# A change to a kernel

A Trainium2 kernel in raw Bass. Each change is traced through the code before it is run; then its result is given, and at the end why.

## The inputs

From the reference program:

~~~python
kernel_name = 'mk_seq_postln_d1_jaxref_r8_17b564'
~~~

The reference program's inputs, by name, type and shape:

~~~text
L0_attn_x: float32 [16, 512, 128]
L0_attn_Wz: float32 [128, 256]
L0_attn_Win: float32 [128, 648]
L0_attn_Wzg: float32 [256, 512]
L0_attn_Wout: float32 [512, 128]
L0_attn_dt_bias: float32 [8]
L0_attn_A_log: float32 [8]
L0_attn_D_param: float32 [8]
L0_ffn_P_w: float32 [64, 128]
L0_ffn_U1: float32 [12, 64]
L0_ffn_U2: float32 [12, 64]
L0_ffn_U3: float32 [12, 64]
L0_ffn_W1: float32 [12, 512, 128]
L0_ffn_W2: float32 [12, 128, 512]
L0_ffn_b2: float32 [12, 128]
~~~

## The kernel

This version passes the check below. Parts that the changes do not touch are left out, as marked.

~~~python
from contextlib import ExitStack
import numpy as np
import concourse.bass as bass
from concourse import mybir
F32 = mybir.dt.float32
F32R = mybir.dt.float32r
I32 = mybir.dt.int32
U32 = mybir.dt.uint32
ALU = mybir.AluOpType
ACT = mybir.ActivationFunctionType
AX = mybir.AxisListType
P = 128
D = 128
NB, T = 16, 512
NC = T // P
H, HD, NS = 8, 64, 64
NQ = H // 2
DI = H * HD
DZ = 2 * D
NK = DZ // P
E, TOPK = 12, 3
HID = 512
NH = HID // P
NG = E * D // T
EG = E // NG
# ... lines 26 to 32 stand in the diff
TT = GB * NC
WP = 2 * HID
ROUND = 1.5 * 2.0 ** 23
def tiles_of(g):
    return -(-((TOPK * GROUPS[g] * T + E * (P - 1)) // P) // 4) * 4
TG = max(tiles_of(g) for g in range(GR))
QUADS = [tiles_of(g) // 4 for g in range(GR)]
TILE0 = [sum(tiles_of(k) for k in range(g)) for g in range(GR + 1)]
XGL, HST, HBL, XPS, IDX, DWN, XQ = 2, 2, 2, 2, 3, 6, 2
# ... lines 42 to 62 left out
        self.before = [sum(counts[:u]) for u in range(len(counts) + 1)]
# ... lines 64 to 68 left out
def layer_program(nc, x, Wz, Win, Wzg, Wout, dt_bias, A_log, D_param, P_w, U1T, U2T, U3T, W1T, W2T, b2, out):
    ctx = ExitStack()
    with ctx:
        at = {}
        def sb(name, shape, dt=F32):
            at[name] = nc.sbuf_base
            return ctx.enter_context(nc.sbuf_tensor(name, shape, dt))
        def over(name, shape, dt, offset):
            return nc.alloc_sbuf_tensor_at(name, shape, dt, offset=offset)
# ... lines 78 to 84 left out
        wzg_hi, wzg_lo = sb("wzg_hi", [P, NK, DI], F32R), sb("wzg_lo", [P, NK, DI], F32R)
        wbdt = sb("wbdt", [P, NS + H])
        wout = sb("wout", [P, NQ, D])
        router = sb("router", [P, NR * E])
        b2_sb = sb("b2_sb", [E, D])
        ident4, upper = sb("ident4", [P, T]), sb("upper", [P, P])
        ident = ident4[:, 0:P]
# ... lines 92 to 96 left out
        x_in = sb("x_in", [P, NC, D])
# ... lines 98 to 102 left out
        Xd = sb("Xd", [P, NC, DI])
        Wt = sb("Wt", [P, 2, 2 * T])
        S, St = sb("S", [P, NC - 1, NQ * HD]), sb("St", [P, NQ * HD])
        ctd = sb("ctd", [P, 2, T - P])
        yt = sb("yt", [P, T])
        zg = sb("zg", [P, NQ, T])
        rates, BT = zg[:, NQ - 1, :], zg[0:NS, NQ - 2, :]
        pw, ut = zg[0:P_w.shape[0], 0, 0:D], zg[0:P_w.shape[0], 0, D:2 * D]
# ... lines 111 to 115 left out
        silu = Wt[:, 0, :].rearrange("p (k t) -> p k t", k=NK)
        pairs_f = Wt[:, 1, 0:DI]
# ... lines 118 to 146 stand in the diff
        rk, ixs = sb("rk", [P, TOPK, TT]), sb("ixs", [P, TOPK, TT], U32)
        wgt, pos_s = sb("wgt", [P, TOPK, TT]), sb("pos_s", [P, TOPK, TT])
# ... lines 149 to 151 left out
        tab_f, tab = sb("tab_f", [1, TG]), sb("tab", [1, 2, TG], I32)
        arena = sb("arena", [P, 8 * T])
        ring = arena[:, 0:4 * T].rearrange("p (r t) -> p r t", r=4)
        zeros = arena[:, 6 * T:8 * T]
        xgl = [arena[:, i * T:(i + 1) * T].rearrange("p (j d) -> p j d", j=4) for i in range(XGL)]
        hst = [arena[:, (2 + i) * T:(3 + i) * T] for i in range(HST)]
        hbl = [arena[:, (4 + i) * T:(5 + i) * T] for i in range(HBL)]
        acc = [arena[:, (6 + i) * T:(7 + i) * T].rearrange("p (c d) -> p c d", c=NC) for i in range(2)]
        acc_odd = sb("acc_odd", [P, D])
# ... lines 161 to 167 stand in the diff
        turn_bank = ctx.enter_context(nc.psum_tensor("turn_bank", [P, T], F32))
# ... lines 169 to 171 left out
        rb = ctx.enter_context(nc.psum_tensor("row_bank", [P, T], F32))
        prods = {}
        def product(name, n, step=1):
            prods[name] = Product(ctx.enter_context(nc.semaphore(name)), name, [n] * NB, step)
        def group_product(name, counts, step=1):
            prods[name] = Product(ctx.enter_context(nc.semaphore(name)), name, counts, step)
        for name, n in dict(
# ... lines 179 to 185 left out
            gelu=NC, ps_tg=NC, g_hi=NC, g_lo=NC, ps_y=NC * NG, comb=NC * (E + 1), ln2_v=7, ln2_s=2, o=1,
# ... lines 187 to 192 stand in the diff
            run_v=[n - 1 for n in GROUPS], ps_cnt=[1] * GR, pos_v=[12] * GR, pos=[1] * GR, tab_v=[3] * GR, tab=[1] * GR,
            scaled=[n * NC * TOPK for n in GROUPS], ps_tx=pairs_in, x_hi=pairs_in, x_lo=pairs_in, ps_h=tiles, h_out=tiles,
        ).items():
            group_product(name, counts)
        sems = {n: ctx.enter_context(nc.semaphore("set_" + n)) for n in
                ("mix_w", "win", "wbdt", "small", "decay_par", "ring0", "ring1", "ring2", "ring3",
                 "w_hi", "w_lo0", "w_lo1", "masks", "cast", "chain", "chain_d", "alog", "ps_r", "router", "pad", "zero_set", "zeroed",
                 "xgl0", "xgl1", "hst0", "hst1", "hbl0", "hbl1", "xps0", "xps1", "accl0", "accl1", "ost0", "ost1", "xst0")}
        waited = {}
        def wait(eng, name, b, k=None):
            p = prods[name]
            v = p.value(b, k)
            seen = waited.setdefault(id(eng), {})
            if v <= 0 or seen.get(name, 0) >= v:
                return
            seen[name] = v
            eng.wait_ge(p.sem, v)
        def landed(eng, name, n, size, each=1):
            if n < 0:
                return
            slot = f"{name}{n % size}"
            v = 16 * each * (n // size + 1)
            seen = waited.setdefault(id(eng), {})
            if seen.get(slot, 0) >= v:
                return
            seen[slot] = v
            eng.wait_ge(sems[slot], v)
        def alone(eng):
            eng.nop(nofuse=True)
        def sig(name, ins):
            p = prods[name]
            p.done += 1
            ins.then_inc(p.sem, p.step)
# ... lines 226 to 229 left out
        def mm3(ps, pairs, start=True, stop=True, before=lambda j: None):
            last = None
            n = len(pairs)
            for j, (s_hi, s_lo, m_hi, m_lo) in enumerate(pairs):
                before(j)
                nc.tensor.matmul(ps, s_hi, m_hi, start=start and j == 0, stop=False)
                nc.tensor.matmul(ps, s_hi, m_lo, start=False, stop=False)
                last = nc.tensor.matmul(ps, s_lo, m_hi, start=False, stop=stop and j == n - 1)
            return last
# ... lines 239 to 247 left out
        def bank_of(use):
            return xb[MIX_USE[use] % NX]
        tok = lambda c: slice(c * P, (c + 1) * P)
        PE, DVE, AC, PO, SP = nc.tensor, nc.vector, nc.scalar, nc.gpsimd, nc.sync
        NW = 2 * E
        CASTS = 9 + NC
        RING = 4
# ... lines 255 to 257 left out
        def w_tile(k):
            if k < E:
                return W1T[:, k, :], w1v[:, k, 0, :], w1v[:, k, 1, :], ring[:, k % RING, :]
# ... lines 261 to 266 stand in the diff
                SP.dma_start(st_win, Win[:, :]).then_inc(sems["win"], 16)
                SP.dma_start(st_wz, Wz[:, :]).then_inc(sems["mix_w"], 16)
                SP.dma_start(st_wzg, Wzg.rearrange("(k p) n -> p k n", p=P)).then_inc(sems["mix_w"], 16)
# ... lines 270 to 288 stand in the diff
                for m, v in ((ident4[:, :], 0.0), (upper[:, :], 1.0), (strict, 1.0)):
# ... lines 290 to 293 left out
                PO.memset(ctd[:, 0, 0:P], 0.0).then_inc(sems["masks"], 1)
# ... lines 295 to 319 left out
                DVE.wait_ge(sems["pad"], 1)
# ... lines 321 to 335 left out
                        DVE.tensor_tensor(lo, src, hi.bitcast(F32), ALU.subtract).then_inc(sems["cast"], 1)
# ... lines 337 to 343 left out
                DVE.tensor_tensor(wxd_lo[:, :], st_x, wxd_hi[:, :].bitcast(F32), ALU.subtract).then_inc(sems["cast"], 1)
                DVE.wait_ge(sems["masks"], 18)
                DVE.tensor_copy(strict_r[:, :], strict).then_inc(sems["cast"], 1)
                DVE.tensor_copy(pick[:, :], pick_f[:, :]).then_inc(sems["cast"], 1)
                DVE.tensor_copy(pairs[:, :], pairs_f).then_inc(sems["cast"], 1)
                DVE.tensor_copy(iota_e[:, :], iota_i[:, :]).then_inc(sems["cast"], 1)
                for c in range(NC):
                    DVE.tensor_copy(rows_s[:, tok(c)], ctd[:, 0, 0:P]).then_inc(sems["cast"], 1)
                DVE.wait_ge(sems["cast"], CASTS)
# ... lines 353 to 361 left out
        def router_product(eng):
            if eng is PE:
                PE.wait_ge(sems["small"], 16 * 6)
                PE.wait_ge(sems["pad"], 2)
                PE.matmul(rb[:, 0:NR * E], pw, ut[:, 0:NR * E], start=True, stop=True).then_inc(sems["ps_r"], 1)
            if eng is DVE:
                DVE.wait_ge(sems["ps_r"], 1)
                DVE.tensor_copy(router[:, :], rb[:, 0:NR * E]).then_inc(sems["router"], 1)
        def split_expert_weights(eng, ks):
            for k in ks:
                _, hi, lo, landing = w_tile(k)
# ... lines 373 to 388 stand in the diff
                ps = mix_bank(b, "xT")
# ... lines 390 to 392 left out
            if eng is AC:
                wait(AC, "ps_xT", b)
                wait(AC, "ps_yq", b - 1)
# ... lines 396 to 453 left out
        def mix_bc(eng, b):
# ... lines 455 to 458 left out
            if eng is AC:
                wait(AC, "ps_BC", b)
                wait(AC, "ps_G", b - 1)
                wait(AC, "ctd", b - 1)
# ... lines 463 to 465 left out
                sig("BC", AC.copy(CT[NS:2 * NS, :], bank_of("BC")[NS:2 * NS, :]))
# ... lines 467 to 473 stand in the diff
        def mix_z(eng, b):
            for k in range(NK):
# ... lines 476 to 480 left out
                if eng is AC:
                    wait(AC, "ps_z", b, k + 1)
                    wait(AC, "ps_yq", b - 1)
# ... lines 484 to 486 left out
                    sig("silu", DVE.scalar_tensor_tensor(silu[:, k, :], silu[:, k, :], 1.0, bank_of(f"z{k}")[:, :],
                                                         ALU.add, ALU.mult))
        def mix_silu_split(eng, b):
            for k in range(NK):
                if eng is AC:
                    wait(AC, "silu", b, k + 1)
                    wait(AC, "ps_yq", b - 1)
                    wait(AC, "state", b - 1)
# ... lines 495 to 503 stand in the diff
                if eng is PE:
                    ps = mix_bank(b, f"X{c}")
                    sig("ps_X", mm3(ps[:, :], [(xT_hi[:, tok(c)], xT_lo[:, tok(c)], wx_hi[:, :], wx_lo[:, :])]))
                if eng is DVE:
# ... lines 508 to 515 stand in the diff
                        delta[:, c, :].unsqueeze(2).to_broadcast([P, H, HD]), ALU.mult))
        def mix_zg(eng, b):
            for q in range(NQ):
                if eng is PE:
# ... lines 520 to 534 stand in the diff
        def inner(rows, sl):
            return rows[sl, :].rearrange("p (c t) -> p c t", c=NC)[:, :, 1:P]
        def mix_rates(eng, b):
# ... lines 538 to 579 left out
        def mix_scores(eng, b):
# ... lines 581 to 598 left out
# ... lines 599 to 609 stand in the diff
                        Xde[:, c, :].rearrange("p (h n) -> p h n", h=H), Xd[:, c, :].rearrange("p (h n) -> p h n", h=H),
                        ends[:, c * H:(c + 1) * H].unsqueeze(2).to_broadcast([P, H, HD]), ALU.mult))
        def mix_states(eng, b):
            N = NQ * HD
# ... lines 614 to 658 left out
        def mix_from_start(eng, b, q):
# ... lines 660 to 665 left out
# ... lines 666 to 672 stand in the diff
# ... lines 673 to 693 left out
            if eng is DVE:
                wait(DVE, "ps_yq", b, q + 1)
                wait(DVE, "zg", b, q + 1)
                sig("gated", DVE.tensor_tensor(zg[:, q, :], bank_of(f"y{q}")[:, :], zg[:, q, :], ALU.mult))
        def mix_out(eng, b):
            if eng is PE:
                wait(PE, "gated", b)
                ps = mix_bank(b, "out")
                for c in range(NC):
                    for q in range(NQ):
                        last = PE.matmul(ps[:, tok(c)], zg[:, q, tok(c)], wout[:, q, :], start=(q == 0), stop=(q == NQ - 1))
# ... lines 705 to 712 stand in the diff
# ... lines 713 to 744 left out
        def place(b):
            g = max(k for k in range(GR) if FIRST[k] <= b)
            return g, b - FIRST[g]
# ... lines 748 to 756 stand in the diff
                wait(PE, "x1", b)
                wait(PE, "xb", b - 1)
# ... lines 759 to 769 stand in the diff
            if eng is PE:
                wait(PE, "x1T", b)
                for c in range(NC):
                    last = PE.matmul(rb[:, c * P:c * P + NR * E], x1T[:, tok(c)], router[:, :], start=True, stop=True)
# ... lines 774 to 780 stand in the diff
# ... lines 781 to 784 left out
            if eng is DVE:
# ... lines 786 to 819 left out
# ... lines 820 to 826 stand in the diff
# ... lines 827 to 853 left out
                sig("rk", DVE.tensor_reduce(rk[:, :, s * NC:(s + 1) * NC], rk_e[:, :, :, :], AX.X, ALU.add))
# ... lines 855 to 863 left out
        def route_rows(eng, b):
            if eng is PE:
                wait(PE, "dwr", b)
                wait(PE, "rk", b)
                alone(PE)
                for c in range(NC):
                    last = PE.transpose(rb[0:DWROW, tok(c)], dwpad[:, c, :], ident[:, :])
                sig("ps_dwT", last)
            if eng is AC:
                wait(AC, "ps_dwT", b)
                sig("dwT", AC.copy(dwT[:, :], rb[0:DWROW, :]))
        def route_b2(eng, b):
# ... lines 876 to 881 left out
# ... lines 882 to 888 stand in the diff
        def positions(eng, g):
            b = FIRST[g + 1] - 1
            nt = GROUPS[g] * NC
            if eng is PE:
                wait(PE, "run", b)
                wait(PE, "xb", b)
# ... lines 895 to 922 left out
                sig("pos", DVE.tensor_tensor(idx[:, g % IDX, :, 0:nt], pos_s[:, :, 0:nt], rk[:, :, 0:nt], ALU.add))
# ... lines 924 to 929 left out
                sig("tab", DVE.tensor_scalar(tab[:, g % 2, :], tab_f[:, :], float(WP), None, ALU.mult))
        def gathered(eng, g):
            if g >= 0:
                for n in range(FIRST[g + 1] * NC - HBL, FIRST[g + 1] * NC):
# ... lines 934 to 946 stand in the diff
        def scale_x(eng, g, t):
            s = FIRST[g] * NC + t
            if eng is AC:
                if t == 0:
                    wait(AC, "x1", FIRST[g + 1] - 1)
# ... lines 952 to 958 stand in the diff
                if t == 0:
# ... lines 960 to 971 stand in the diff
            if eng is SP:
                if q == 0:
                    for s in range(FIRST[g + 1] * NC - XPS, FIRST[g + 1] * NC):
                        landed(SP, "xps", s, XPS, TOPK)
# ... lines 976 to 982 stand in the diff
                landed(PE, "xgl", n // 2, XGL)
                wait(PE, "x_lo", 0, n - 1)
                for j in range(2):
                    last = PE.transpose(tp[n % 2][:, tok(j)], xgl[n // 2 % XGL][:, 2 * (n % 2) + j, :], ident[:, :])
                sig("ps_tx", last)
        def split_slots(eng, g, p):
            n = 2 * sum(QUADS[:g]) + p
            hi, lo = xq_hi[:, n % XQ, :], xq_lo[:, n % XQ, :]
            if eng is AC:
# ... lines 992 to 994 left out
                else:
                    wait(AC, "ps_h", g - 1, 4 * QUADS[g - 1] + 2 * (p - XQ) + 2 if g else None)
# ... lines 997 to 1000 left out
        def expert_in(eng, g, j):
            n = 2 * sum(QUADS[:g]) + j // 2
# ... lines 1003 to 1008 stand in the diff
# ... lines 1009 to 1012 left out
        def evict_in(eng, g, j):
# ... lines 1014 to 1019 stand in the diff
            v = TILE0[g] + j
            if eng is SP:
                if j == 0:
                    gathered(SP, g - 2)
                wait(SP, "h_out", g, j + 1)
                SP.dma_start(hs[g % 2][j * P:(j + 1) * P, :], hst[v % HST]).then_inc(sems[f"hst{v % HST}"], 16)
        def gather_h(eng, g, t, k):
            n = FIRST[g] * NC + t
            if eng is PO:
# ... lines 1029 to 1031 left out
                if k == 0:
                    if n >= HBL:
# ... lines 1034 to 1040 stand in the diff
            if eng is AC:
                landed(AC, "hbl", n, HBL, TOPK)
                sig("gelu", AC.activation(hbl[n % HBL], hbl[n % HBL], ACT.Gelu))
# ... lines 1044 to 1046 left out
        def turn_hidden(eng, g, t):
            n = FIRST[g] * NC + t
            if eng is PE:
                wait(PE, "gelu", n // NC, n % NC + 1)
                combined(PE, n - 1, 1)
                for k in range(NH):
                    last = PE.transpose(yb[0][:, tok(k)], hbl[n % HBL][:, tok(k)], ident[:, :])
                sig("ps_tg", last)
        def split_hidden(eng, g, t):
            n = FIRST[g] * NC + t
            b, c = divmod(n, NC)
            if eng is AC:
                wait(AC, "ps_tg", b, c + 1)
                if n:
                    wait(AC, "ps_y", (n - 1) // NC, ((n - 1) % NC + 1) * NG)
                sig("g_hi", AC.copy(gt_hi[:, :], yb[0][:, :]))
            if eng is DVE:
                wait(DVE, "g_hi", b, c + 1)
                sig("g_lo", DVE.tensor_tensor(gt_lo[:, :], yb[0][:, :], gt_hi[:, :].bitcast(F32), ALU.subtract))
        def load_acc(eng, b):
            if eng is SP:
                if b == 0:
                    zeroed(SP)
                landed(SP, "ost", b - 2, 2)
                landed(SP, "xst", b, 1)
                SP.dma_start(acc[b % 2], xbs[b].rearrange("(c p) d -> p c d", p=P)).then_inc(sems[f"accl{b % 2}"], 16)
        def expert_out(eng, g, i):
            t, m = divmod(i, NG)
            n = FIRST[g] * NC + t
            b, c = divmod(n, NC)
# ... lines 1077 to 1082 stand in the diff
                                                        for k in range(NH)]))
        def combine(eng, g, i):
# ... lines 1085 to 1108 left out
        def finish_root(eng, b):
            if eng is AC:
                norm_stats(AC, b, "ln2", acc[b % 2])
        def finish(eng, b):
            norm_apply(eng, b, "ln2", acc[b % 2], acc[b % 2], "o", lambda: None)
            if eng is SP:
# ... lines 1115 to 1239 stand in the diff
            mix_X(eng, b, range(NC))
            router_product(eng)
# ... lines 1242 to 1284 stand in the diff
        block = ctx.enter_context(nc.Block())
# ... lines 1286 to 1311 left out
        U1T=lay(np.asarray(L0_ffn_U1).T), U2T=lay(np.asarray(L0_ffn_U2).T), U3T=lay(np.asarray(L0_ffn_U3).T),
        W1T=lay(np.asarray(L0_ffn_W1).transpose(2, 0, 1)),
        W2T=lay(w2.transpose(2, 0, 1).reshape(w2.shape[2], -1)),
        b2=lay(L0_ffn_b2),
# ... lines 1316 to 1322 left out
~~~

## The check

Each version is built for the chip and then run in the instruction-level simulator with its race detector on. The run must end, and the outputs must be finite and agree with the reference within bounds. A version can fail by a data race, a semaphore race, a deadlock, NaN or inf, wrong values, a read of memory that it has not written, or a refusal by the build. The simulator fills memory that was never written with NaN and refuses most reads of bytes that still belong to an earlier tile.

## Change 1, to the kernel above

~~~diff
--- before.py
+++ after.py
@@ -26,7 +26,7 @@
 NR = 3
 DTROW = 64
 DWROW = 32
-GROUPS = (2, 2, 2, 2, 2, 2, 2, 2)
+GROUPS = (1, 2, 2, 2, 2, 2, 2, 2, 1)
 GR = len(GROUPS)
 FIRST = tuple(sum(GROUPS[:g]) for g in range(GR + 1))
 GB = max(GROUPS)
@@ -118,29 +118,29 @@
         strict = Wt[:, 0, 0:P]
         Xde = Wt[:, :, :].rearrange("p a b -> p (a b)")[:, 0:(NC - 1) * DI].rearrange("p (c n) -> p c n", c=NC - 1)
         silu_hi = over("silu_hi", [P, NK, T], F32R, at["S"])
-        silu_lo = [over("silu_lo0", [P, T], F32R, at["ctd"])[:, :], over("silu_lo1", [P, T], F32R, at["yt"])[:, :]]
+        silu_lo = over("silu_lo", [P, NK, T], F32R, at["Wt"])
         x1g = sb("x1g", [P, GB, NC, D])
         x1T = yt[:, :]
         dwT = yt[0:DWROW, :]
-        flat_k = zg[:, 0, 0:TOPK * 2 * NC * E]
+        route_w = Wt[:, 1, :]
+        n_dw, n_mx, n_hot, n_rank = TOPK * 2 * NC * E, NC * NR * 8, TOPK * NC * NR * E, TOPK * NC * E
+        flat_k = route_w[:, 0:n_dw]
         dw_k = flat_k.rearrange("p (k r c e) -> p k r c e", k=TOPK, r=2, c=NC)
         lg = flat_k[:, 0:NC * NR * E].rearrange("p (g e) -> p g e", e=E)
         m01 = flat_k[:, 0:NC * E].rearrange("p (c e) -> p c e", e=E)
-        mx = zg[:, 0, TOPK * 2 * NC * E:TOPK * 2 * NC * E + NC * NR * 8].rearrange("p (g j) -> p g j", j=8)
+        mx = route_w[:, n_dw:n_dw + n_mx].rearrange("p (g j) -> p g j", j=8)
         ix = sb("ix", [P, NC * NR, 8], U32)
-        route_w = Wt[:, 1, :]
-        n_hot = TOPK * NC * NR * E
-        n_rank = TOPK * NC * E
-        hot = zg[:, 1, 0:n_hot].rearrange("p (k g e) -> p k g e", k=TOPK, e=E)
-        rk_e = route_w[:, n_hot:n_hot + n_rank].rearrange("p (k c e) -> p k c e", k=TOPK, c=NC)
-        pos_e = route_w[:, n_hot + n_rank:n_hot + n_rank + TOPK * TT * E].rearrange("p (k t e) -> p k t e", k=TOPK, t=TT)
-        tab_e = route_w[0:1, 0:TG * E].rearrange("p (j e) -> p j e", e=E)
+        route_c = ctd[:, :, :].rearrange("p a b -> p (a b)")
+        hot = route_c[:, 0:n_hot].rearrange("p (k g e) -> p k g e", k=TOPK, e=E)
+        rk_e = route_c[:, n_hot:n_hot + n_rank].rearrange("p (k c e) -> p k c e", k=TOPK, c=NC)
+        pos_e = route_c[:, 0:TOPK * TT * E].rearrange("p (k t e) -> p k t e", k=TOPK, t=TT)
+        tab_e = route_c[0:1, TOPK * TT * E:TOPK * TT * E + TG * E].rearrange("p (j e) -> p j e", e=E)
         em, wall = sb("em", [P, NC * NR, TOPK]), sb("wall", [P, TOPK, NC * NR])
         ssum, srec = sb("ssum", [P, NC * NR]), sb("srec", [P, NC * NR])
         dwpad = sb("dwpad", [P, NC, DWROW])
         dw2 = sb("dw2", [P, DWN, NC, E])
         M, run, run_new = sb("M", [P, NC, E]), sb("run", [P, E]), sb("run_new", [P, E])
-        xbuf = Xd[:, NC - 1, :].rearrange("p (c d) -> p c d", c=NC)
+        xbuf = yt[:, :].rearrange("p (c d) -> p c d", c=NC)
         st6, mv, nrm = sb("st6", [P, NC, 6]), sb("mv", [P, NC, 2]), sb("nrm", [P, 6, NC])
         st6o, mvo, nrmo = sb("st6o", [P, NC, 6]), sb("mvo", [P, NC, 2]), sb("nrmo", [P, 6, NC])
         norm_of = {"ln1": (st6, mv, nrm), "ln2": (st6o, mvo, nrmo)}
@@ -161,7 +161,7 @@
         xps = sb("xps", [P, XPS, TOPK, D])
         xq_hi, xq_lo = sb("xq_hi", [P, XQ, 2 * P], F32R), sb("xq_lo", [P, XQ, 2 * P], F32R)
         gt_hi, gt_lo = sb("gt_hi", [P, T], F32R), sb("gt_lo", [P, T], F32R)
-        xs = nc.dram_tensor("xs", (TG * P, D), F32, kind="Internal").ap()
+        xs = [nc.dram_tensor(f"xs{i}", (TG * P, D), F32, kind="Internal").ap() for i in range(2)]
         hs = [nc.dram_tensor(f"hs{i}", (TG * P, HID), F32, kind="Internal").ap() for i in range(2)]
         xbs = nc.dram_tensor("xbs", (NB, T, D), F32, kind="Internal").ap()
         xb = [ctx.enter_context(nc.psum_tensor(f"mix_bank{n}", [P, T], F32)) for n in range(NX)]
@@ -187,6 +187,7 @@
         ).items():
             product(name, n)
         product("x_in", 1, 16)
+        product("xr", 1, 16)
         pairs_in = [2 * sum(QUADS)]
         tiles = [tiles_of(g) for g in range(GR)]
         for name, counts in dict(
@@ -261,6 +262,12 @@
             kc, g = divmod(k - E, NG)
             cols = slice(g * T, (g + 1) * T)
             return W2T[kc * P:(kc + 1) * P, cols], w2_hi[:, kc, cols], w2_lo[:, kc, cols], ring[:, k % RING, :]
+        def load_expert_weights(k):
+            if k >= RING:
+                SP.wait_ge(sems["w_hi"], k - RING + 1)
+                SP.wait_ge(sems[f"w_lo{k % 2}"], (k - RING) // 2 + 1)
+                SP.wait_ge(sems[f"ring{k % RING}"], 16 * (k // RING))
+            SP.dma_start(ring[:, k % RING, :], w_tile(k)[0]).then_inc(sems[f"ring{k % RING}"], 16)
         def setup(eng):
             if eng is SP:
                 SP.dma_start(x_in[:, :, :], x[0].rearrange("(c p) d -> p c d", p=P)).then_inc(prods["x_in"].sem, 16)
@@ -270,19 +277,14 @@
                 SP.dma_start(bias_b[:, :], dt_bias.partition_broadcast(P)).then_inc(sems["decay_par"], 16)
                 SP.dma_start(neg_a[:, :], A_log.partition_broadcast(P)).then_inc(sems["decay_par"], 16)
                 SP.dma_start(d_b[:, :], D_param.partition_broadcast(P)).then_inc(sems["decay_par"], 16)
-                for k in range(NW):
-                    if k == RING:
-                        SP.dma_start(wout[:, :, :], Wout.rearrange("(q p) n -> p q n", p=P)).then_inc(sems["small"], 16)
-                        SP.dma_start(pw, P_w[:, :]).then_inc(sems["small"], 16)
-                        SP.wait_ge(sems["pad"], 2)
-                        for r, u in enumerate((U1T, U2T, U3T)):
-                            SP.dma_start(ut[:, r * E:(r + 1) * E], u[:, :]).then_inc(sems["small"], 16)
-                        SP.dma_start(b2_sb[:, :], b2[:, :]).then_inc(sems["small"], 16)
-                    if k >= RING:
-                        SP.wait_ge(sems["w_hi"], k - RING + 1)
-                        SP.wait_ge(sems[f"w_lo{k % 2}"], (k - RING) // 2 + 1)
-                        SP.wait_ge(sems[f"ring{k % RING}"], 16 * (k // RING))
-                    SP.dma_start(ring[:, k % RING, :], w_tile(k)[0]).then_inc(sems[f"ring{k % RING}"], 16)
+                SP.dma_start(wout[:, :, :], Wout.rearrange("(q p) n -> p q n", p=P)).then_inc(sems["small"], 16)
+                SP.dma_start(pw, P_w[:, :]).then_inc(sems["small"], 16)
+                SP.wait_ge(sems["pad"], 2)
+                for r, u in enumerate((U1T, U2T, U3T)):
+                    SP.dma_start(ut[:, r * E:(r + 1) * E], u[:, :]).then_inc(sems["small"], 16)
+                SP.dma_start(b2_sb[:, :], b2[:, :]).then_inc(sems["small"], 16)
+                for k in range(RING):
+                    load_expert_weights(k)
             if eng is PO:
                 PO.memset(wbdt[:, :], 0.0).then_inc(sems["pad"], 1)
                 PO.memset(ut, 0.0).then_inc(sems["pad"], 1)
@@ -373,16 +375,15 @@
                 if eng is AC:
                     AC.wait_ge(sems[f"ring{k % RING}"], 16 * (k // RING + 1))
                     AC.copy(hi, landing).then_inc(sems["w_hi"], 1)
+                if eng is SP and k + RING < NW:
+                    load_expert_weights(k + RING)
                 if eng is (PO, DVE)[k % 2]:
                     eng.wait_ge(sems["w_hi"], k + 1)
                     eng.tensor_tensor(lo, landing, hi.bitcast(F32), ALU.subtract).then_inc(sems[f"w_lo{k % 2}"], 1)
-        def expert_weights_ready(eng):
-            if eng in (PE, DVE, AC, SP, PO):
-                eng.wait_ge(sems["w_lo0"], NW // 2)
-                eng.wait_ge(sems["w_lo1"], NW // 2)
-                eng.wait_ge(sems["w_hi"], NW)
-            if eng is PE:
-                eng.wait_ge(sems["router"], 1)
+        def expert_weights_ready(eng, n):
+            eng.wait_ge(sems["w_lo0"], n // 2)
+            eng.wait_ge(sems["w_lo1"], n // 2)
+            eng.wait_ge(sems["w_hi"], n)
         def mix_x(eng, b):
             if eng is PE:
                 wait(PE, "x_in", b)
@@ -467,7 +468,6 @@
         def mix_load_next(eng, b):
             if eng is SP:
                 wait(SP, "ps_xT", b)
-                wait(SP, "x1", b)
                 sig("x_in", SP.dma_start(x_in[:, :, :], x_rows(b + 1)))
         def x_rows(b):
             return x[b].rearrange("(c p) d -> p c d", p=P)
@@ -495,9 +495,7 @@
                     sig("silu_hi", AC.copy(silu_hi[:, k, :], silu[:, k, :]))
                 if eng is PO:
                     wait(PO, "silu_hi", b, k + 1)
-                    wait(PO, "ps_b2", b - 1)
-                    wait(PO, "ps_yq", b - 1)
-                    sig("silu_lo", PO.tensor_tensor(silu_lo[k], silu[:, k, :], silu_hi[:, k, :].bitcast(F32),
+                    sig("silu_lo", PO.tensor_tensor(silu_lo[:, k, :], silu[:, k, :], silu_hi[:, k, :].bitcast(F32),
                                                     ALU.subtract))
         def mix_X(eng, b, cs):
             for c in cs:
@@ -508,8 +506,6 @@
                     wait(DVE, "ps_X", b, c + 1)
                     wait(DVE, "ps_yq", b - 1)
                     wait(DVE, "a_split", b)
-                    if c == NC - 1:
-                        landed(DVE, "xst", b - 1, 1)
                     sig("Xd", DVE.tensor_tensor(
                         Xd[:, c, :].rearrange("p (h n) -> p h n", h=H),
                         bank_of(f"X{c}")[:, :].rearrange("p (h n) -> p h n", h=H),
@@ -520,15 +516,13 @@
                     wait(PE, "silu_lo", b)
                     ps = mix_bank(b, f"zg{q}")
                     w = slice(q * P, (q + 1) * P)
-                    sig("ps_zg", mm3(ps[:, :], [(wzg_hi[:, k, w], wzg_lo[:, k, w], silu_hi[:, k, :], silu_lo[k])
+                    sig("ps_zg", mm3(ps[:, :], [(wzg_hi[:, k, w], wzg_lo[:, k, w], silu_hi[:, k, :], silu_lo[:, k, :])
                                                 for k in range(NK)]))
                 if eng is AC:
                     wait(AC, "ps_zg", b, q + 1)
                     wait(AC, "ps_out", b - 1)
                     wait(AC, "ps_G", b)
                     wait(AC, "cum_lo", b)
-                    wait(AC, "rk", b - 1)
-                    wait(AC, "wgt", b - 1)
                     sig("zg", AC.copy(zg[:, q, :], bank_of(f"zg{q}")[:, :]))
         RATES, RATES_LO = slice(0, H), slice(LOROW, LOROW + H)
         CUM, CUM_LO = slice(DTROW, DTROW + H), slice(DTROW + LOROW, DTROW + LOROW + H)
@@ -599,11 +593,8 @@
             if eng is PO:
                 for c in range(NC - 1):
                     wait(PO, "ends", b)
-                    wait(PO, "rk", b - 1)
                     wait(PO, "wgt", b - 1)
-                    if b and place(b)[1] == 0:
-                        wait(PO, "pos", place(b)[0] - 1)
-                        wait(PO, "tab", place(b)[0] - 1)
+                    wait(PO, "ps_zg", b)
                     wait(PO, "Xd", b, c + 1)
                     wait(PO, "silu_lo", b)
                     sig("Xde", PO.tensor_tensor(
@@ -666,7 +657,10 @@
             if eng is DVE:
                 wait(DVE, "ps_decb", b, q + 1)
                 wait(DVE, "BC", b)
-                wait(DVE, "ps_zg", b)
+                wait(DVE, "rk", b - 1)
+                if b and place(b)[1] == 0:
+                    wait(DVE, "pos", place(b)[0] - 1)
+                    wait(DVE, "tab", place(b)[0] - 1)
                 wait(DVE, "ps_yq", b if q >= 2 else b - 1, q - 1 if q >= 2 else None)
                 sig("ctd", DVE.tensor_tensor(ctd[:, q % 2, :], bank_of(f"decb{q}")[:, 0:cols], CT[:, P:T], ALU.mult))
         def mix_y(eng, b, q):
@@ -705,8 +699,16 @@
                 sig("ps_out", last)
             if eng is DVE:
                 wait(DVE, "ps_out", b)
-                sig("v", DVE.tensor_tensor(x_in[:, :, :], bank_of("out")[:, :].rearrange("p (c d) -> p c d", c=NC),
-                                           x_in[:, :, :], ALU.add))
+                wait(DVE, "xr", b)
+                sig("v", DVE.tensor_tensor(x1g[:, b % GB, :, :], bank_of("out")[:, :].rearrange("p (c d) -> p c d", c=NC),
+                                           x1g[:, b % GB, :, :], ALU.add))
+        def mix_residual(eng, b):
+            if eng is SP:
+                if b >= GB:
+                    wait(SP, "xb", b - GB)
+                    g, s = place(b - GB)
+                    wait(SP, "scaled", g, TOPK * NC * (s + 1))
+                sig("xr", SP.dma_start(x1g[:, b % GB, :, :], x_rows(b)))
         def norm_stats(eng, b, pre, src):
             st6, mv, nrm = norm_of[pre]
             veps, lnv, r0 = (nrm[:, k, :] for k in range(3))
@@ -748,9 +750,8 @@
         def route_norm(eng, b):
             if eng is DVE:
                 wait(DVE, "v", b)
-            norm_stats(eng, b, "ln1", x_in)
-            g, s = place(b)
-            norm_apply(eng, b, "ln1", x_in, x1g[:, s, :, :], "x1", lambda: wait(DVE, "scaled", g - 1, TOPK * NC * (s + 1)))
+            norm_stats(eng, b, "ln1", x1g[:, b % GB, :, :])
+            norm_apply(eng, b, "ln1", x1g[:, b % GB, :, :], x1g[:, b % GB, :, :], "x1", lambda: None)
         def route_transpose(eng, b):
             g, s = place(b)
             if eng is PE:
@@ -759,11 +760,11 @@
                 if s == 0:
                     wait(PE, "pos_v", g - 1, 1)
                 for c in range(NC):
-                    last = PE.transpose(rb[:, tok(c)], x1g[:, s, c, :], ident[:, :])
+                    last = PE.transpose(rb[:, tok(c)], x1g[:, b % GB, c, :], ident[:, :])
                 sig("ps_x1T", last)
             if eng is AC:
                 wait(AC, "ps_x1T", b)
-                wait(AC, "ps_zg", b)
+                landed(AC, "xst", b - 1, 1)
                 sig("x1T", AC.copy(x1T, rb[:, :]))
         def route_logits(eng, b):
             g, s = place(b)
@@ -774,7 +775,7 @@
                 sig("ps_lg", last)
             if eng is AC:
                 wait(AC, "ps_lg", b)
-                wait(AC, "dwr", b - 1)
+                wait(AC, "ps_yq", b)
                 sig("lg", AC.copy(lg[:, :, :].rearrange("p (c r) e -> p c (r e)", c=NC),
                                   rb[:, :].rearrange("p (c n) -> p c n", c=NC)[:, :, 0:NR * E]))
         def route_weights(eng, b):
@@ -820,7 +821,7 @@
                 DVE.tensor_tensor(dw2[:, b % DWN, :, :], dw_k[:, 0, 0], dw_k[:, 2, 0], ALU.add)
                 wait(DVE, "ps_dwT", b - 1)
                 sig("dwr", DVE.tensor_tensor(dwpad[:, :, 0:E], dw_k[:, 0, 1], dw_k[:, 2, 1], ALU.add))
-                wait(DVE, "scaled", g - 1, TOPK * NC * (s + 1))
+                wait(DVE, "scaled", g - 1, TOPK * NC * min(s + 1, GROUPS[g - 1]))
                 wait(DVE, "pos", g - 1)
                 DVE.tensor_copy(wgt[:, :, mine], wv[:, :, :, 0])
                 sig("wgt", DVE.tensor_copy(ixs[:, :, mine], ix[:, :, :].rearrange("p (c r) j -> p j c r", c=NC)[:, 0:TOPK, :, 0]))
@@ -882,7 +883,7 @@
             if eng is DVE:
                 wait(DVE, "ps_b2", b)
                 landed(DVE, "xst", b - 1, 1)
-                sig("xb", DVE.tensor_tensor(xbuf[:, :, :], rb[:, :].rearrange("p (c d) -> p c d", c=NC), x1g[:, s, :, :], ALU.add))
+                sig("xb", DVE.tensor_tensor(xbuf[:, :, :], rb[:, :].rearrange("p (c d) -> p c d", c=NC), x1g[:, b % GB, :, :], ALU.add))
             if eng is SP:
                 wait(SP, "xb", b)
                 SP.dma_start(xbs[b].rearrange("(c p) d -> p c d", p=P), xbuf[:, :, :]).then_inc(sems["xst0"], 16)
@@ -934,13 +935,14 @@
                     landed(eng, "hbl", n, HBL, TOPK)
         def slot_of(g, k, t):
             return bass.IndirectOffsetOnAxis(ap=idx[:, g % IDX, k, t:t + 1], axis=0)
-        CLEARS = -(-TG // 8)
+        CLEARS = 2 * -(-TG // 8)
         def clear_slots(eng, n):
             if eng is SP:
                 if n == 0:
                     SP.wait_ge(sems["zero_set"], 1)
-                r0, r1 = n * 8 * P, min((n + 1) * 8 * P, TG * P)
-                SP.dma_start(xs[r0:r1, :].rearrange("(j p) d -> p j d", p=P),
+                to, r0 = xs[n % 2], n // 2 * 8 * P
+                r1 = min(r0 + 8 * P, TG * P)
+                SP.dma_start(to[r0:r1, :].rearrange("(j p) d -> p j d", p=P),
                              zeros[:, 0:r1 - r0].rearrange("p (j d) -> p j d", d=D)).then_inc(sems["zeroed"], 16)
         def zeroed(eng):
             eng.wait_ge(sems["zeroed"], 16 * CLEARS)
@@ -952,7 +954,7 @@
                     wait(AC, "wgt", FIRST[g + 1] - 1)
                 landed(AC, "xps", s - XPS, XPS, TOPK)
                 for k in range(TOPK):
-                    sig("scaled", AC.activation(xps[:, s % XPS, k, :], x1g[:, t // NC, t % NC, :], ACT.Copy, scale=wgt[:, k, t:t + 1]))
+                    sig("scaled", AC.activation(xps[:, s % XPS, k, :], x1g[:, (FIRST[g] + t // NC) % GB, t % NC, :], ACT.Copy, scale=wgt[:, k, t:t + 1]))
         def scatter_x(eng, g, t):
             s = FIRST[g] * NC + t
             if eng is PO:
@@ -960,12 +962,12 @@
                     wait(PO, "pos", g)
                     if g == 0:
                         zeroed(PO)
-                    else:
-                        for q in range(QUADS[g - 1] - XGL, QUADS[g - 1]):
-                            landed(PO, "xgl", sum(QUADS[:g - 1]) + q, XGL)
+                    if g >= 2:
+                        for q in range(QUADS[g - 2] - XGL, QUADS[g - 2]):
+                            landed(PO, "xgl", sum(QUADS[:g - 2]) + q, XGL)
                 wait(PO, "scaled", g, TOPK * (t + 1))
                 for k in range(TOPK):
-                    PO.indirect_dma_start(out=xs[:, :], out_offset=slot_of(g, k, t), in_=xps[:, s % XPS, k, :],
+                    PO.indirect_dma_start(out=xs[g % 2][0:tiles_of(g) * P, :], out_offset=slot_of(g, k, t), in_=xps[:, s % XPS, k, :],
                                           in_offset=None).then_inc(sems[f"xps{s % XPS}"], 16)
         def load_slots(eng, g, q):
             n = sum(QUADS[:g]) + q
@@ -976,7 +978,9 @@
                 if n >= XGL:
                     landed(SP, "xgl", n - XGL, XGL)
                     wait(SP, "ps_tx", 0, 2 * (n - XGL + 1))
-                SP.dma_start(xgl[n % XGL], xs[q * T:(q + 1) * T, :].rearrange("(j p) d -> p j d", p=P)).then_inc(sems[f"xgl{n % XGL}"], 16)
+                if n == 0:
+                    expert_weights_ready(SP, NW)
+                SP.dma_start(xgl[n % XGL], xs[g % 2][q * T:(q + 1) * T, :].rearrange("(j p) d -> p j d", p=P)).then_inc(sems[f"xgl{n % XGL}"], 16)
         def turn_slots(eng, g, p):
             n = 2 * sum(QUADS[:g]) + p
             if eng is PE:
@@ -1003,6 +1007,8 @@
             if eng is PE:
                 if j == 0:
                     wait(PE, "tab", g)
+                    if g == 0:
+                        expert_weights_ready(PE, E)
                 at = PE.value_load(tab[0:1, g % 2, j:j + 1], min_val=0, max_val=(E - 1) * WP)
                 wait(PE, "x_lo", 0, n + 1)
                 wait(PE, "h_out", g - 1 if j == 0 else g, None if j == 0 else j)
@@ -1014,6 +1020,8 @@
             v = TILE0[g] + j
             if eng is AC:
                 wait(AC, "ps_h", g, j + 1)
+                if v == 0:
+                    expert_weights_ready(AC, NW)
                 landed(AC, "hst", v - HST, HST)
                 sig("h_out", AC.copy(hst[v % HST], hbank[:, :]))
         def store_in(eng, g, j):
@@ -1034,7 +1042,7 @@
                         wait(PO, "ps_tg", (n - HBL) // NC, (n - HBL) % NC + 1)
                 else:
                     PO.wait_ge(sems[f"hbl{n % HBL}"], 16 * (TOPK * (n // HBL) + k))
-                PO.indirect_dma_start(out=hbl[n % HBL], out_offset=None, in_=hs[g % 2][:, :], in_offset=slot_of(g, k, t),
+                PO.indirect_dma_start(out=hbl[n % HBL], out_offset=None, in_=hs[g % 2][0:tiles_of(g) * P, :], in_offset=slot_of(g, k, t),
                                       compute_op=ALU.add if k else ALU.bypass).then_inc(sems[f"hbl{n % HBL}"], 16)
         def expert_gelu(eng, g, t):
             n = FIRST[g] * NC + t
@@ -1077,6 +1085,8 @@
             w = slice(m * T, (m + 1) * T)
             if eng is PE:
                 wait(PE, "g_lo", b, c + 1)
+                if n == 0 and m == 0:
+                    expert_weights_ready(PE, NW)
                 if m != 1:
                     combined(PE, *((n - 1, 2) if m == 0 else (n, 0)))
                 sig("ps_y", mm3(yb[(m + 1) % 2][:, :], [(gt_hi[:, tok(k)], gt_lo[:, tok(k)], w2_hi[:, k, w], w2_lo[:, k, w])
@@ -1115,125 +1125,170 @@
                 wait(SP, "o", b)
                 SP.dma_start(out[b].rearrange("(c p) d -> p c d", p=P), acc[b % 2]).then_inc(sems[f"ost{b % 2}"], 16)
         HOOKS = 21
-        XS, LS = 10, 13
-        YS, AHEAD = 18, 12
-        def due(at, span, n):
-            return range(max(0, n * at // span), max(0, min(n, n * (at + 1) // span))) if at < span else range(0)
-        def share(eng, b, i):
-            now = b * HOOKS + i
+        END = NB * HOOKS
+        SCATTERS, FILL = 0.8, 6
+        def plan():
+            at_hook = {}
+            def put(now, what, *args):
+                at_hook.setdefault(now, {}).setdefault(what, []).append(args)
+            tile_hook, job_hook, turn_hook = 0, 0.0, []
             for g in range(GR):
-                at, span, nt = now - FIRST[g + 1] * HOOKS, HOOKS * GROUPS[g], GROUPS[g] * NC
-                dy = at - span - YS
-                d2 = dy + AHEAD
-                jobs = nt * NG
-                if at < 0 or dy > span + 8:
-                    continue
-                j, tiles_in = at - LS, 4 * QUADS[g]
-                if j == -2:
-                    for q in range(XGL):
-                        load_slots(eng, g, q)
-                if j == -1:
-                    turn_slots(eng, g, 0)
-                    split_slots(eng, g, 0)
-                if 0 <= j < tiles_in:
-                    expert_in(eng, g, j)
-                    evict_in(eng, g, j)
-                    p, r = divmod(j, 2)
-                    if r == 0 and p + 1 < 2 * QUADS[g]:
-                        turn_slots(eng, g, p + 1)
-                        split_slots(eng, g, p + 1)
-                        if p % 2 == 0 and p // 2 + XGL < QUADS[g]:
-                            load_slots(eng, g, p // 2 + XGL)
-                    store_in(eng, g, j)
-                for k in reversed(range(TOPK)):
-                    for t in due(d2 - k, span, nt):
-                        if t % NC == 0 and k == 0:
-                            load_acc(eng, FIRST[g] + t // NC)
-                        gather_h(eng, g, t, k)
-                for t in due(d2 - 4, span, nt):
-                    expert_gelu(eng, g, t)
-                for i in due(dy - 4, span, jobs):
-                    if i % (NC * NG) == NC * NG - 1:
-                        finish(eng, FIRST[g] + i // (NC * NG))
-                for i in due(dy - 2, span, jobs):
-                    if i % (NC * NG) == NC * NG - 1:
-                        finish_root(eng, FIRST[g] + i // (NC * NG))
-                if dy == -1 and g == 0:
-                    turn_hidden(eng, 0, 0)
-                    split_hidden(eng, 0, 0)
-                for i in due(dy, span, jobs):
-                    expert_out(eng, g, i)
-                    combine(eng, g, i)
-                    if i % NG == NG - 1 and (i < jobs - 1 or g + 1 < GR):
-                        after = (g, i // NG + 1) if i < jobs - 1 else (g + 1, 0)
-                        turn_hidden(eng, *after)
-                        split_hidden(eng, *after)
-                for t in due(at - 1, XS, nt):
-                    scatter_x(eng, g, t)
-                for t in due(at, XS, nt):
-                    scale_x(eng, g, t)
-            if HOOKS <= now < HOOKS + CLEARS:
-                clear_slots(eng, now - HOOKS)
-        TAIL = 2 * HOOKS * GROUPS[-1] + YS + 8
+                ended, nt = FIRST[g + 1] * HOOKS - 1, GROUPS[g] * NC
+                for t in range(nt):
+                    now = ended + 1 + int(t / SCATTERS)
+                    put(now, "scale", g, t)
+                    put(now + 1, "scatter", g, t)
+                tile_hook = max(tile_hook, now + 3)
+                put(tile_hook - 2, "first_load", g)
+                put(tile_hook - 1, "first_turn", g)
+                for j in range(4 * QUADS[g]):
+                    put(tile_hook, "tile", g, j)
+                    tile_hook += 1
+                ready = tile_hook - 1 + FILL
+                for t in range(nt):
+                    b, c = FIRST[g] + t // NC, t % NC
+                    turn = max(turn_hook[-1][1] if turn_hook else 0, ready)
+                    turn_at = max(turn, ready)
+                    for k in range(TOPK):
+                        put(turn_at - 5 + k, "gather", g, t, k)
+                    if c == 0:
+                        put(turn_at - 5, "acc", b)
+                    put(turn_at - 1, "gelu", g, t)
+                    put(turn_at, "turn", g, t)
+                    job_hook = max(job_hook, turn_at + 1.0)
+                    for m in range(NG):
+                        put(int(job_hook), "job", g, t * NG + m)
+                        last = int(job_hook)
+                        job_hook += HOOKS / (NC * NG) if job_hook < END else 1.0
+                    turn_hook.append((n_of(g, t), last))
+                    if c == NC - 1:
+                        put(last + 2, "root", b)
+                        put(last + 4, "finish", b)
+            for k in range(NW):
+                put(k // 2, "weights", k)
+            for n in range(CLEARS):
+                put(8 + n, "clear", n)
+            return at_hook
+        def n_of(g, t):
+            return FIRST[g] * NC + t
+        PLAN = plan()
+        LAST = max(PLAN)
+        def share(eng, now):
+            todo = PLAN.get(now, {})
+            for g, in todo.get("first_load", ()):
+                for q in range(XGL):
+                    load_slots(eng, g, q)
+            for g, in todo.get("first_turn", ()):
+                turn_slots(eng, g, 0)
+                split_slots(eng, g, 0)
+            for g, j in todo.get("tile", ()):
+                expert_in(eng, g, j)
+                evict_in(eng, g, j)
+                p, r = divmod(j, 2)
+                if r == 0 and p + 1 < 2 * QUADS[g]:
+                    turn_slots(eng, g, p + 1)
+                    split_slots(eng, g, p + 1)
+                    if p % 2 == 0 and p // 2 + XGL < QUADS[g]:
+                        load_slots(eng, g, p // 2 + XGL)
+                store_in(eng, g, j)
+            for b, in todo.get("acc", ()):
+                load_acc(eng, b)
+            for g, t in todo.get("gelu", ()):
+                expert_gelu(eng, g, t)
+            for b, in todo.get("finish", ()):
+                finish(eng, b)
+            for b, in todo.get("root", ()):
+                finish_root(eng, b)
+            for g, i in todo.get("job", ()):
+                expert_out(eng, g, i)
+                combine(eng, g, i)
+            for g, t in todo.get("turn", ()):
+                turn_hidden(eng, g, t)
+                split_hidden(eng, g, t)
+            for g, t, k in todo.get("gather", ()):
+                gather_h(eng, g, t, k)
+            for g, t in todo.get("scatter", ()):
+                scatter_x(eng, g, t)
+            for g, t in todo.get("scale", ()):
+                scale_x(eng, g, t)
+            for k, in todo.get("weights", ()):
+                split_expert_weights(eng, [k])
+            for n, in todo.get("clear", ()):
+                clear_slots(eng, n)
+        def front_x(eng, b):
+            mix_x(eng, b)
+            if b + 1 < NB:
+                mix_load_next(eng, b)
         def body(eng, b):
             more = b + 1 < NB
-            mix_silu_split(eng, b)
-            mix_X(eng, b, range(1, NC))
-            share(eng, b, 0)
-            mix_rates(eng, b)
-            mix_zg(eng, b)
-            share(eng, b, 1)
-            mix_scores(eng, b)
-            share(eng, b, 2)
-            mix_states(eng, b)
-            mix_decay(eng, b, 0)
-            share(eng, b, 3)
+            hook = [b * HOOKS]
+            def tick():
+                share(eng, hook[0])
+                hook[0] += 1
             for q in range(NQ):
                 mix_from_start(eng, b, q)
                 mix_decay(eng, b, 2 * q + 1)
-                share(eng, b, 4 + 2 * q)
+                tick()
                 if q < NQ - 1:
                     mix_decay(eng, b, 2 * q + 2)
                 mix_y(eng, b, q)
-                share(eng, b, 5 + 2 * q)
+                tick()
+            mix_residual(eng, b)
+            if more:
+                front_x(eng, b + 1)
+            tick()
             mix_out(eng, b)
-            share(eng, b, 12)
-            route_norm(eng, b)
-            share(eng, b, 13)
-            if more:
-                mix_load_next(eng, b)
-            route_transpose(eng, b)
-            share(eng, b, 14)
-            route_logits(eng, b)
-            if more:
-                mix_x(eng, b + 1)
-            share(eng, b, 15)
-            route_weights(eng, b)
             if more:
                 mix_dt(eng, b + 1)
                 mix_bc(eng, b + 1)
-            share(eng, b, 16)
-            route_rank(eng, b)
-            share(eng, b, 17)
+            tick()
+            route_norm(eng, b)
             if more:
                 mix_z(eng, b + 1)
+            tick()
+            if more:
+                mix_silu_split(eng, b + 1)
+            tick()
+            route_transpose(eng, b)
+            if more:
+                mix_X(eng, b + 1, [0, 1])
+            tick()
+            route_logits(eng, b)
+            if more:
+                mix_X(eng, b + 1, [2, 3])
+            tick()
+            if more:
+                mix_rates(eng, b + 1)
+            tick()
+            route_weights(eng, b)
+            if more:
+                mix_zg(eng, b + 1)
+            tick()
+            route_rank(eng, b)
+            tick()
+            if more:
+                mix_scores(eng, b + 1)
             route_rows(eng, b)
-            share(eng, b, 18)
+            tick()
             route_b2(eng, b)
-            share(eng, b, 19)
+            tick()
             if more:
-                mix_X(eng, b + 1, [0])
+                mix_states(eng, b + 1)
             if place(b)[1] == GROUPS[place(b)[0]] - 1:
                 positions(eng, place(b)[0])
-            share(eng, b, 20)
-        def first_body(eng, b):
-            mix_x(eng, b)
+            tick()
+            if more:
+                mix_decay(eng, b + 1, 0)
+            tick()
+            assert hook[0] == (b + 1) * HOOKS
+        def first_front(eng, b):
+            front_x(eng, b)
             neg_a_ready(eng)
             if eng is PE:
                 PE.wait_ge(sems["wbdt"], 2)
             mix_dt(eng, b)
             if eng is PE:
-                PE.wait_ge(sems["cast"], 7 + NC)
+                PE.wait_ge(sems["cast"], CASTS)
             mix_bc(eng, b)
             mix_z(eng, b)
             mix_silu_split(eng, b)
@@ -1242,43 +1297,16 @@
             mix_rates(eng, b)
             mix_zg(eng, b)
             mix_scores(eng, b)
-            split_expert_weights(eng, range(0, 4))
             mix_states(eng, b)
             mix_decay(eng, b, 0)
-            k = 4
-            for q in range(NQ):
-                mix_from_start(eng, b, q)
-                mix_decay(eng, b, 2 * q + 1)
-                split_expert_weights(eng, range(k, k + 2))
-                if q < NQ - 1:
-                    mix_decay(eng, b, 2 * q + 2)
-                mix_y(eng, b, q)
-                split_expert_weights(eng, range(k + 2, k + 4))
-                k += 4
-            split_expert_weights(eng, range(k, NW))
-            mix_out(eng, b)
-            expert_weights_ready(eng)
-            route_norm(eng, b)
-            mix_load_next(eng, b)
-            route_transpose(eng, b)
-            route_logits(eng, b)
-            mix_x(eng, b + 1)
-            route_weights(eng, b)
-            mix_dt(eng, b + 1)
-            mix_bc(eng, b + 1)
-            route_rank(eng, b)
-            mix_z(eng, b + 1)
-            route_rows(eng, b)
-            route_b2(eng, b)
-            mix_X(eng, b + 1, [0])
         def program(eng):
             waited[id(eng)] = {}
             setup(eng)
-            first_body(eng, 0)
-            for b in range(1, NB):
+            first_front(eng, 0)
+            for b in range(NB):
                 body(eng, b)
-            for now in range(NB * HOOKS, NB * HOOKS + TAIL):
-                share(eng, now // HOOKS, now % HOOKS)
+            for now in range(END, LAST + 1):
+                share(eng, now)
             if eng is SP:
                 for b in range(NB - 2, NB):
                     landed(SP, "ost", b, 2)
~~~

### Trace

1. Hunks in order.
- `GROUPS` becomes nine groups, sizes 1,2×7,1.
- `silu_lo` moves over `Wt`; `flat_k`, `mx` move to `Wt[:,1]`; `hot`, `rk_e`, `pos_e`, `tab_e` to `ctd`; `xbuf` to `yt`.
- `xs` is doubled and `xr` added.
- `load_expert_weights` is factored out, setup loads only `RING` tiles, and `expert_weights_ready` takes a count.
- `mix_load_next` loses `x1`; `silu_lo`, `Xd`, `zg`, `Xde`, `ctd` change waits.
- The residual arrives by DMA in `x1g[b % GB]`; norm runs in place; `x1T`, `lg`, `wgt`, `xb` change waits or indices.
- Clears, scatter and load use the new `xs` buffers, scale a new `x1g` index and gather a row slice of `hs[g % 2]`; `plan()` replaces `due`; `body` is re-pipelined with block b+1's front inside block b.

2. Shapes. `tiles_of` for one block: (1536+1524)//128 = 23, rounded to 24. For two: 4596//128 = 35, rounded to 36, so TG = 36. `n_dw`=288 and `n_mx`=96 end at 384 of 1024. `n_hot`=432 and `n_rank`=144 end at 576 of `ctd`'s 768. `pos_e` takes 288 and `tab_e` 432, ending at 720. All fit. A one-block group needs at most 3060 slots, and `xs[g % 2][0:tiles_of(g) * P, :]` has 3072 rows.

3. `silu_lo` covers exactly `Wt[:,0,:]`, the bytes of `silu`. Does the subtraction destroy something still needed? Input and output name the same elements, and `wait(PO, "silu_hi", b, k + 1)` has the hi copy made first. The PE reads `silu_lo[:, k, :]` in zg. `Xde` overwrites floats 0..1535 of `Wt`, and its new `wait(PO, "ps_zg", b)` closes that.

4. `flat_k` at `Wt[:,1,0:288]` against `Xde`. `lg` of b now waits `ps_yq` b, so state and score reads are over. `Xde` of b+1 waits `wgt` b, signalled by DVE after the dw reads. The dropped `dwr` b-1 wait is covered: `ps_yq` b follows `Xde` b, which followed `wgt` b-1. A read of `m01` in the rank lines cannot be seen. `silu` of b+1 uses only `Wt[:,0]`, so it does not meet `lg`.

5. `ctd`. `hot` of b is written after `lg`, hence after `ps_yq` b. `ctd` of b+1 waits `rk` b and, when b+1 opens a group, `pos` and `tab`: after block 0, `place(1)[1] == 0` gives group 0. `positions` in the body of b precedes `mix_from_start` in the body of b+1, so DVE has issued the producers it waits for. No cycle.

6. `yt`. `x1T` waits `landed(AC, "xst", b - 1, 1)`, so the store of the old `xbuf` has been read. `dwT` follows `ps_dwT`, which follows the logits; `xbuf` follows `ps_b2`, which read `dwT`. Could a mixer write hit `yt` while the store of `xbuf` runs? Lines 673 to 693 are left out. The printed uses were `silu_lo1`, `x1T` and `dwT`, and the old `x1T` wait on `ps_zg` matches them. No printed line writes it elsewhere.

7. Residual. `x1g[b % 2]` is reloaded in body b. For b=2 it waits `xb` 0 and `scaled` group 0, planned at hooks 21 to 24, before hook 50. For b=3 it waits `scaled` group 1 for block 1 (hooks 63 to 66), and the DMA is issued before hook 71. `v` waits `xr` b. Transpose, `xb` and scaling all index the same parity: group 1, t=0 gives (1+0)%2=1. `x_in` is now read only by `mix_x`, so `ps_xT` suffices for its reload.

8. `wgt` of group 1, s=1: min(2,1)=1 gives 12 scaled tiles of group 0, all that exist. The count is reachable.

9. Weights. SP loads k+4 after `w_hi` ≥ k+1, `w_lo[k%2]` ≥ k//2+1 and the slot's previous landing; for k=0 that is 1, 1 and 16. NW=24 is issued over hooks 0 to 11. PE's first expert tile at hook 27 waits `E`: 6, 6 and 12, covering W1. W2 waits `NW`. The arena reuse by `xgl` and `hst` waits `NW` on SP and AC. Six `small` DMAs still match 16*6.

10. The removed block also carried PE's wait on `router`. Who orders `router` before the logits? DVE copies it in `router_product`, ahead of `v` of block 0, and PE reaches the logits only after `x1` and `x1T`, which follow `v`. The Trainium skill's PSUM page calls the VectorE queue strict FIFO; its VectorE page warns of unsynchronised same-engine reads. Here a cross-engine reader waits on a later DVE completion, after `router`'s, so it is ordered. `rb` is protected likewise.

11. Plan by hand. Group 0: scales at 21 to 24, tiles 27 to 50, ready 56, jobs to about 78. Group 1: scales 63 to 71, tiles 74 to 109, ready 115, jobs to about 157. Group 2: tiles 116 to 151, ready 157. Group 6: tiles 284 to 319. Group 7: 326 to 361. Group 8: 362 to 385.
- `idx`: `positions(3)` is near hook 145 with group 0 gathered by 76; `positions(8)` near 334 with group 5's gathers issued by about 320.
- `hs`: group 3 stores at 158, group 1's last gather is near 149.
- `tab`: `positions(8)` follows group 6's tiles.
- `dw2`: block 1 is combined by about 137, block 7 writes its slot after 147.

12. Contiguous groups 7 and 8: first load at 360 needs the last transposes of group 7, issued at j=32, hook 358. First turn at 361 needs `ps_h` 36-4+2 = 34, i.e. j=33 at hook 359. Both are already issued, though `first_turn` precedes `tile` in `share`.

13. Tail: after hook 336 jobs are one hook apart, so turns are 3 apart. A gather at turn-5 needs the turn two tiles earlier, at turn-6. `load_acc` for b comes at least 7 hooks after the last job of b-2, whose finish comes at +4. No wait points forward.

14. `yb[0]`: job m=2 uses `yb[1]`, and the turn in the same hook waits `combined(PE, n - 1, 1)`. Holds.

15. DRAM: `CLEARS` = 10 over hooks 8 to 17, last rows 4096 to 4608 in each buffer. Scatter 0 waits all ten; scatter g≥2 waits the loads of g-2. Slots not rewritten hold finite old rows.

16. Banks. PE now issues `xT` of b+1 before `out` of b. If `mix_bank` waited on `v` b for `xT`, that would be a cycle; lines 42 to 62 and 239 to 247 are left out. `BT` and the rates still follow `mix_out` on PE, so `zg` is not overwritten early.

17. Weighing. Printed lines give a closed order for each moved buffer and a plan whose waits all point to the same hook or an earlier one. The riskiest new access is the `ctd` overlay, closed by `wait(DVE, "rk", b - 1)` with `pos` and `tab`. The bank rotation around `xT` and `out`, and unseen uses of `yt`, remain as doubt. A pass is the forecast.

Verdict before the run: it passes the check (chance of passing: 70 in 100).

### Result

The version passed the check.

## Why change 1 passed

A near version deadlocked:

~~~text
DeadlockException: Deadlock detected!
simulate(): machine quiescent with 10 timeline(s) still parked — deadlock:
  Core 0: DVE waits for ACT, ACT waits for PE, PE waits for DVE.
  Core 0: DVE is stuck at I-16134 (TensorCopy, kernel.py:826): scaled (Sem182) is 12 and must be >= 24. ACT I-21781 (Activation, kernel.py:957) would add 1, but comes 6 instructions after I-21772, where ACT is stuck; 179 more instructions would add to it.
  Core 0: ACT is stuck at I-21772 (TensorCopy, kernel.py:875): ps_dwT (Sem161) is 2 and must be >= 3. PE I-2644 (Matmult, kernel.py:871) would add 1, but comes 4 instructions after I-2640, where PE is stuck; 13 more instructions would add to it.
[cut]
~~~

From that version to this one:

~~~diff
--- before.py
+++ after.py
@@ -822,5 +822,5 @@
                 wait(DVE, "ps_dwT", b - 1)
                 sig("dwr", DVE.tensor_tensor(dwpad[:, :, 0:E], dw_k[:, 0, 1], dw_k[:, 2, 1], ALU.add))
-                wait(DVE, "scaled", g - 1, TOPK * NC * (s + 1))
+                wait(DVE, "scaled", g - 1, TOPK * NC * min(s + 1, GROUPS[g - 1]))
                 wait(DVE, "pos", g - 1)
                 DVE.tensor_copy(wgt[:, :, mine], wv[:, :, :, 0])
~~~

The cut into unequal groups could most easily have broken at the wait before `wgt` is rewritten. `GROUPS` starts `(1, 2, ...)`, so block 2 has g=1, s=1, while group 0 signals `scaled` only 1·4·3 = 12 times. The changed line asks for `TOPK * NC * min(s + 1, GROUPS[g - 1])` = 12, which group 0 supplies alone.

The near version asks for `TOPK * NC * (s + 1)` = 24. The message shows exactly that: DVE is at a TensorCopy, with `scaled` at 12 and needing 24. The next 12 increments belong to group 1. Its scaling is planned from hook 63, after block 2's body. ACT must first pass `dwT` of block 2, where it is stuck with `ps_dwT` at 2 of 3. PE would supply that, but `route_rows` makes it wait on `rk` of block 2, which DVE signals after `wgt`. The printed part of the message says that PE waits for DVE but does not name the semaphore, so `rk` is the likely one.

The smaller count is also sufficient: group 0 used only the first four columns of `wgt`, and s=1 writes the next four. Only g=1 has a second block after a one-block group. The rule comes from the code: a counted wait may not exceed what its group produces before the waiter must move. The message confirms it.

The trace in hindsight. The forecast was right. Step 8 decided it: min(2,1)=1 gives 12, all that group 0 signals. Step 11 has hook counts slightly off. "jobs to about 78" is 76 (the last job's `job_hook` is 76.25), "jobs to about 157" is 156, "combined by about 137" is 135, "last gather is near 149" is 148, and group 5's gathers "issued by about 320" end at 316. Its orderings stand. Step 17 called the `ctd` overlay riskiest, while the near version failed at the wait of step 8. Steps 4, 6 and 16 left doubts on omitted lines (`m01`, `yt`, the bank rotation of `xT` and `out`). The simulator's pass settles them for the check only; a run on a chip is not run.

To carry over. When equal groups become unequal, recount every wait that applies the current group's block index to the previous group's product, at each small-to-large step. Check both that the count is reachable and that it still covers the columns being overwritten.
